# FFN tail: reordered and split final product step, with per-product hand-off to the closing sums

A Trainium2 kernel in raw Bass, reviewed for correctness before it was run.

## The reference

~~~python
import numpy as np
import jax
import jax.numpy as jnp
def _softmax(x, axis=-1):
    return jax.nn.softmax(x, axis=axis)
def _gelu(x):
    return jax.nn.gelu(x, approximate=True)
def _silu(x):
    return jax.nn.silu(x)
def _sigmoid(x):
    return jax.nn.sigmoid(x)
def _layernorm(x, axis=-1, eps=1e-5):
    m = jnp.mean(x, axis=axis, keepdims=True)
    v = jnp.var(x, axis=axis, keepdims=True)
    return (x - m) / jnp.sqrt(v + eps)
def _scatter_add(tgt, idx, src, axis=0):
    return tgt.at[idx].add(src)
def _segment_sum(src, seg, n):
    return jax.ops.segment_sum(src, seg, n)
kernel_name = 'mk_adj_ffn_d1_adj_256_5c46cc'
def setup_inputs(seed: int = 0):
    np.random.seed(seed)
    _w = jnp.asarray
    def _rec_inputs():
        import jax
        import jax.numpy as jnp
        _gk = jax.random.key(seed)
        x = -0.0002928 + 1 * jax.random.normal(jax.random.fold_in(_gk, 1), (16, 1024, 256), jnp.float32)
        _a = jax.random.bernoulli(jax.random.fold_in(_gk, 2), 0.015625, (16, 1024, 1024))
        _a = jnp.logical_or(_a, jnp.swapaxes(_a, -1, -2))
        _a = jnp.logical_or(_a, jnp.eye(1024, dtype=bool))
        adj = _a.astype(jnp.int32)
        return x, adj
    x, adj = _rec_inputs()
    def _L0_gnn_setup():
        import jax, jax.numpy as jnp
        import numpy as np
        B, N, DIN, DOUT = (16, 1024, 256, 256)
        NEG_SLOPE = 0.2
        key = jax.random.key(seed)
        k1, k2, k3, k4 = jax.random.split(key, 4)
        h = jax.random.normal(k1, (B, N, DIN), dtype=jnp.float32)
        adj_mask = jax.random.randint(k2, (B, N, N), 0, 2, dtype=jnp.int32)
        W = jax.random.normal(k3, (DOUT, DIN), dtype=jnp.float32) * (1.0 / np.sqrt(DIN))
        a = jax.random.normal(k4, (2 * DOUT,), dtype=jnp.float32) * (1.0 / np.sqrt(2 * DOUT))
        return {'h': h, 'adj_mask': adj_mask, 'W': W, 'a': a}
    _L0_gnn_all = _L0_gnn_setup()
    _L0_gnn_in = {k: v for k, v in _L0_gnn_all.items() if k in ('W', 'a', )}
    del _L0_gnn_all
    def _L0_ffn_setup():
        import jax, jax.numpy as jnp
        import numpy as np
        BN_EPS = 0.001
        def _bn(h, g, b, m, v):
            return g * (h - m) * jax.lax.rsqrt(v + BN_EPS) + b
        key = jax.random.key(seed)
        ks = jax.random.split(key, 8)
        B, F, Df = (256, 64, 256)
        E, H, D = (8, 256, 256)
        s1 = 1.0 / np.sqrt(Df)
        s2 = 1.0 / np.sqrt(H)
        return {'x': jax.random.normal(ks[0], (B, F, Df), jnp.float32), 'Wr': jax.random.normal(ks[1], (Df, E), jnp.float32) * s1, 'br': jnp.zeros((E,), jnp.float32), 'W1': jax.random.normal(ks[2], (E, Df, H), jnp.float32) * s1, 'b1': jnp.zeros((E, H), jnp.float32), 'g1': jnp.ones((E, H), jnp.float32), 'be1': jnp.zeros((E, H), jnp.float32), 'm1': jnp.zeros((E, H), jnp.float32), 'v1': jnp.ones((E, H), jnp.float32), 'W2': jax.random.normal(ks[3], (E, H, H), jnp.float32) * s2, 'b2': jnp.zeros((E, H), jnp.float32), 'g2': jnp.ones((E, H), jnp.float32), 'be2': jnp.zeros((E, H), jnp.float32), 'm2': jnp.zeros((E, H), jnp.float32), 'v2': jnp.ones((E, H), jnp.float32), 'Wo': jax.random.normal(ks[4], (E, H, D), jnp.float32) * s2, 'bo': jnp.zeros((E, D), jnp.float32)}
    _L0_ffn_all = _L0_ffn_setup()
    _L0_ffn_in = {k: v for k, v in _L0_ffn_all.items() if k in ('Wr', 'br', 'W1', 'b1', 'g1', 'be1', 'm1', 'v1', 'W2', 'b2', 'g2', 'be2', 'm2', 'v2', 'Wo', 'bo', )}
    del _L0_ffn_all
    return {
        "x": x,
        "adj": adj,
        "L0_gnn_W": _L0_gnn_in["W"],
        "L0_gnn_a": _L0_gnn_in["a"],
        "L0_ffn_Wr": _L0_ffn_in["Wr"],
        "L0_ffn_br": _L0_ffn_in["br"],
        "L0_ffn_W1": _L0_ffn_in["W1"],
        "L0_ffn_b1": _L0_ffn_in["b1"],
        "L0_ffn_g1": _L0_ffn_in["g1"],
        "L0_ffn_be1": _L0_ffn_in["be1"],
        "L0_ffn_m1": _L0_ffn_in["m1"],
        "L0_ffn_v1": _L0_ffn_in["v1"],
        "L0_ffn_W2": _L0_ffn_in["W2"],
        "L0_ffn_b2": _L0_ffn_in["b2"],
        "L0_ffn_g2": _L0_ffn_in["g2"],
        "L0_ffn_be2": _L0_ffn_in["be2"],
        "L0_ffn_m2": _L0_ffn_in["m2"],
        "L0_ffn_v2": _L0_ffn_in["v2"],
        "L0_ffn_Wo": _L0_ffn_in["Wo"],
        "L0_ffn_bo": _L0_ffn_in["bo"],
    }
def reference(x, adj, L0_gnn_W, L0_gnn_a, L0_ffn_Wr, L0_ffn_br, L0_ffn_W1, L0_ffn_b1, L0_ffn_g1, L0_ffn_be1, L0_ffn_m1, L0_ffn_v1, L0_ffn_W2, L0_ffn_b2, L0_ffn_g2, L0_ffn_be2, L0_ffn_m2, L0_ffn_v2, L0_ffn_Wo, L0_ffn_bo):
    import jax
    import jax.numpy as jnp
    def _L0_gnn_ref(h, adj_mask, W, a):
        import jax, jax.numpy as jnp
        import numpy as np
        B, N, DIN, DOUT = (16, 1024, 256, 256)
        NEG_SLOPE = 0.2
        Wh = jnp.einsum('bnd,od->bno', h, W)
        d = Wh.shape[-1]
        a1, a2 = (a[:d], a[d:])
        ei = Wh @ a1
        ej = Wh @ a2
        e = ei[:, :, None] + ej[:, None, :]
        e = jnp.where(e > 0, e, NEG_SLOPE * e)
        e = jnp.where(adj_mask == 0, -jnp.inf, e)
        alpha = jax.nn.softmax(e, axis=-1)
        alpha = jnp.where(jnp.isnan(alpha), 0.0, alpha)
        h_out = jnp.einsum('bij,bjo->bio', alpha, Wh)
        return h_out
    def _L0_ffn_ref(x, Wr, br, W1, b1, g1, be1, m1, v1, W2, b2, g2, be2, m2, v2, Wo, bo):
        import jax, jax.numpy as jnp
        import numpy as np
        BN_EPS = 0.001
        def _bn(h, g, b, m, v):
            return g * (h - m) * jax.lax.rsqrt(v + BN_EPS) + b
        feat = jnp.mean(x, axis=0)
        w = jax.nn.softmax(feat @ Wr + br, axis=-1)
        h = jnp.einsum('bfd,edh->bfeh', x, W1) + b1
        h = jax.nn.relu(_bn(h, g1, be1, m1, v1))
        h = jnp.einsum('bfeh,ehk->bfek', h, W2) + b2
        h = jax.nn.relu(_bn(h, g2, be2, m2, v2))
        y = jnp.einsum('bfeh,ehd->bfed', h, Wo) + bo
        return jnp.einsum('bfed,fe->bfd', y, w)
    x = x + _L0_gnn_ref(_layernorm(x, axis=-1), adj, L0_gnn_W, L0_gnn_a)
    x = x + _L0_ffn_ref(_layernorm(x, axis=-1), L0_ffn_Wr, L0_ffn_br, L0_ffn_W1, L0_ffn_b1, L0_ffn_g1, L0_ffn_be1, L0_ffn_m1, L0_ffn_v1, L0_ffn_W2, L0_ffn_b2, L0_ffn_g2, L0_ffn_be2, L0_ffn_m2, L0_ffn_v2, L0_ffn_Wo, L0_ffn_bo)
    return x
_drawn_inputs = setup_inputs
def setup_inputs(seed=0):
    import zlib
    import numpy as np
    out = dict(_drawn_inputs(seed))
    spreads = {'L0_ffn_br': (0.0, 0.1),
     'L0_ffn_b1': (0.0, 0.43),
     'L0_ffn_g1': (1.0, 0.2),
     'L0_ffn_be1': (0.0, 0.44),
     'L0_ffn_m1': (0.0, 0.424),
     'L0_ffn_v1': (1.0, 0.6),
     'L0_ffn_b2': (0.0, 0.308),
     'L0_ffn_g2': (1.0, 0.2),
     'L0_ffn_be2': (0.0, 0.312),
     'L0_ffn_m2': (0.0, 0.315),
     'L0_ffn_v2': (1.0, 0.6),
     'L0_ffn_bo': (0.0, 0.1)}
    factors = {}
    for name, (base, spread) in spreads.items():
        noise = np.random.default_rng([zlib.crc32(name.encode()), seed]).standard_normal(out[name].shape)
        drawn = base * np.exp(spread * noise) if base else spread * noise
        out[name] = jnp.asarray(drawn.astype(out[name].dtype))
    for name, factor in factors.items():
        out[name] = (out[name] * factor).astype(out[name].dtype)
    return out
~~~

## The kernel before

This version passed the check below.

Parts that the change does not touch are left out, as marked.

~~~python
from contextlib import ExitStack
import concourse.bass as bass
import concourse.mybir as mybir
FP32 = mybir.dt.float32
FP32R = mybir.dt.float32r
INT32 = mybir.dt.int32
ALU = mybir.AluOpType
ACT = mybir.ActivationFunctionType
AX = mybir.AxisListType
P = 128
BANK = 512
LN_EPS = 1e-5
BN_EPS = 1e-3
SLOPE = 0.2
EDGE_UNIT = 2.0 ** -64
TINY = 1e-30
DMA = 16
def wait(eng, sem, value):
    if isinstance(value, int) and value <= 0:
        return
    eng.wait_ge(sem, value)
def bits(ap):
# ... lines 23 to 27 left out
class TileNorm:
# ... lines 29 to 39 left out
    def mean_var(self, dve, n, waited):
        if not waited:
            dve.wait_ge(self.stat, self.CT * n)
        for s in range(self.CT):
# ... lines 44 to 58 left out
def program(nc, x, adj, W, a, Wr, br, W1, b1, g1, be1, m1, v1, W2, b2, g2, be2, m2, v2, Wo, bo, out):
    B, N, D = x.shape
    E = Wr.shape[1]
    KB = D // P
    TB = N // P
    CT = BANK // P
    CH = N // BANK
    assert B % 2 == 0 and D == 2 * P and CH == 2 and E == 8 and TB == 8
    x1_dram = nc.dram_tensor("x1_scratch", [CH, B, P, CT, D], FP32, kind="Internal").ap()
    w_dram = nc.dram_tensor("w_scratch", [E, CH, BANK], FP32, kind="Internal").ap()
    wo_dram = nc.dram_tensor("wo_scratch", [E, P, 2, 7, P], FP32, kind="Internal").ap()
    persistent = ExitStack()
    with persistent:
        def keep(name, shape, dt=FP32):
            return persistent.enter_context(nc.sbuf_tensor(name, shape, dt))
# ... lines 74 to 83 left out
        def keep_sem(name):
            return persistent.enter_context(nc.semaphore(name))
# ... lines 86 to 92 left out
def attention_block(nc, x, adj, W, a, W1, W2, x1_dram, ident, minus_half, ln_eps, w12_hi, w12_lo, feat_sum,
                    small_dram, small_sb, norm, ffn_x1, ffn_x1_in):
    B, N, D = x.shape
    E = W1.shape[0]
    KB, TB, CT = D // P, N // P, BANK // P
    PAIRS = B // 2
    UT = 2 * TB
    DX = D + 2
    HEADS = TB // 2
    Wr, br, bo, bn1, bn2 = small_dram
    wr_sb, br_sb, bo_sb, bn_scale, bn_shift = small_sb
    EK = E * KB
    NORM_SLOT = UT - 7
    EP = E // PAIRS
    TASKS = 2 * EP
    TASK_SLOTS = UT // TASKS
    assert E % PAIRS == 0 and UT % TASKS == 0
    ctx = ExitStack()
    with ctx:
        def sb(name, shape, dt=FP32):
            return ctx.enter_context(nc.sbuf_tensor(name, shape, dt))
        def ps(name, shape, dt=FP32):
            return ctx.enter_context(nc.psum_tensor(name, shape, dt))
        def sem(name):
            return ctx.enter_context(nc.semaphore(name))
# ... lines 118 to 164 left out
        S = {n: sem(n) for n in names}
# ... lines 166 to 190 left out
        def _(sp):
# ... lines 192 to 219 left out
            def slot(k, u, last):
                ok, t, n = tile_at(k, u, 1, last)
                if ok:
                    wait(sp, S["x1_ready"], n)
                    it = t % TB
                    sp.dma_start(x1_dram[it // CT, 2 * k + t // TB, :, it % CT, :],
# ... lines 226 to 229 left out
                if ok:
                    wait(sp, S["masked_ready"], n - 2)
                    load_adj(2 * k + t // TB, t % TB, t % 2)
                if u >= 0 and u % TASK_SLOTS == TASK_SLOTS // 2:
                    i = u // TASK_SLOTS + 1
                    if i < TASKS or not last:
                        wait(sp, S["w12_lo_ready"], k * TASKS + (i - 1))
                        load_weights(k + i // TASKS, i % TASKS)
                if last and u == NORM_SLOT - 1:
# ... lines 239 to 254 left out
        def _(pool):
# ... lines 256 to 276 left out
            def split_weights_lo(k, i):
                layer, e = task_at(k, i)
                pool.wait_ge(S["w12_hi_ready"], k * TASKS + (i + 1))
                pool.tensor_tensor(w12_lo[:, layer, e, :], w_stage[i % 2][:, :], bits(w12_hi[:, layer, e, :]),
                                   ALU.subtract).then_inc(S["w12_lo_ready"], 1)
            def slot(k, u, last):
                ok, t, n = tile_at(k, u, 2, last)
# ... lines 284 to 334 left out
        def _(pe):
# ... lines 336 to 345 left out
            def head_transpose(b, j, i, turn, first=False):
                xT, _, _ = (first_head if first else later_head)(j)
                if j == 0:
                    wait(pe, S["ej_rows_ready"], b)
                elif not first:
                    pe.wait_ge(S["wh_lo_ready"], b * TB + 2 * j)
# ... lines 352 to 377 left out
            def slot(k, u, last_pair):
# ... lines 379 to 382 left out
                if ok:
                    pe.wait_ge(S["probs_ready"], n)
                    wait(pe, S["pT_lo_ready"], n - 2)
                    for j in range(TB):
                        last = pe.transpose(pT_ps[t % 2][:, j, :], scores[t % 4][:, j * P:(j + 1) * P], ident[:, :])
# ... lines 388 to 391 left out
                if ok:
                    pe.wait_ge(S["pT_lo_ready"], n)
                    wait(pe, S["x1_ready"], n - 2)
                    i, acc = parity(t), attn_ps[:, t % 2, 0:D]
                    for j in range(TB):
# ... lines 397 to 422 left out
        def _(act):
            act.wait_ge(S["wT_ready"], 1)
            act.activation(wx[:, :, :], head_ps[:, :, 0:DX], ACT.Copy).then_inc(S["wx_ready"], 1)
            def head_hT(b, j, first=False):
                xT, hT_j, _ = (first_head if first else later_head)(j)
# ... lines 428 to 444 left out
            def split_weights_hi(k, i):
                layer, e = task_at(k, i)
                act.wait_ge(stage_in[i % 2], DMA * (k * EP + (i // 2 + 1)))
                act.activation(w12_hi[:, layer, e, :], w_stage[i % 2][:, :], ACT.Copy).then_inc(S["w12_hi_ready"], 1)
            def relu(k, u, last):
                ok, t, n = tile_at(k, u, 5, last)
                if ok:
                    act.wait_ge(S["masked_ready"], n)
                    wait(act, S["lrelu_ready"], n - 2)
                    act.activation(upper[t % 2][:, :], scores[t % 4][:, :], ACT.Relu, scale=1.0 - 1.0 / SLOPE,
                                   bias=e_cols[parity(t)][:, (t % TB) ^ 1, 0:1]).then_inc(S["upper_ready"], 1)
            def upper_half(k, u, last):
                ok, t, n = tile_at(k, u, 3, last)
                if ok:
                    act.wait_ge(S["pT_ready"], n)
                    wait(act, S["attn_ready"], n - 2)
                    act.activation(pT_hi[t % 2][:, :, :], pT_ps[t % 2][:, :, :], ACT.Copy) \
                        .then_inc(S["pT_hi_ready"], 1)
            def slot(k, u, last):
# ... lines 464 to 483 left out
                if ok:
                    act.wait_ge(S["lrelu_ready"], n)
                    act.activation(neg_max[:, c], row_max[:, c], ACT.Copy, scale=-1.0).then_inc(S["negmax_ready"], 1)
                if post:
                    act.wait_ge(S["x1_negmean_ready"], pn)
# ... lines 489 to 512 left out
        def _(dve):
# ... lines 514 to 529 left out
            def head_mean_var(b, j, waited):
                if not waited:
                    dve.wait_ge(S["xs_stat"], 2 * (b * HEADS + (j + 1)))
                for c in range(2):
                    last = dve.bn_aggr(xs_mv[:, j, 1 - c, :], xs_stats[:, j, c, :])
                last.then_inc(S["xs_mv_ready"], 1)
            def head_wh(b, j, i, first=False):
                _, _, acc = (first_head if first else later_head)(j)
                for c in range(2):
# ... lines 539 to 543 left out
                    dve.scalar_tensor_tensor(wh_lo[i][:, t, :], acc[:, 1 - c, 0:D], rstd, bits(wh_hi[i][:, t, :]),
                                             ALU.mult, ALU.subtract).then_inc(S["wh_lo_ready"], 1)
            def slot(k, u, last):
                head = head_at(k, u, last)
# ... lines 548 to 578 left out
                if ok:
                    dve.wait_ge(adj_in[t % 2], DMA * (k * (UT // 2) + (t // 2 + 1)))
                    if t % TB == 0:
                        dve.wait_ge(S["ej_rows_ready"], 2 * k + (t // TB + 1))
                    wait(dve, S["pT_ready"], n - 4)
                    dve.scalar_tensor_tensor(scores[t % 4][:, :], adj_sb[t % 2][:, :], 0.0, ej_rows[parity(t)][:, :],
                                             ALU.is_equal, ALU.add).then_inc(S["masked_ready"], 1)
                ok, t, n = tile_at(k, u, 3, last)
                if ok:
                    if stats:
                        dve.wait_ge(S["xs_stat"], 2 * ((2 * k + stats[0]) * HEADS + stats[1] + 1))
                    dve.wait_ge(S["pT_hi_ready"], n)
                    wait(dve, S["attn_ready"], n - 2)
                    dve.tensor_tensor(pT_lo[t % 2][:, :, :], pT_ps[t % 2][:, :, :], bits(pT_hi[t % 2][:, :, :]),
                                      ALU.subtract).then_inc(S["pT_lo_ready"], 1)
                if stats:
                    head_mean_var(2 * k + stats[0], stats[1], ok)
# ... lines 596 to 627 left out
            BIAS, GAMMA, BETA, MEAN, VAR = range(5)
# ... lines 629 to 645 left out
                slot(PAIRS - 1, u, True)
def ffn_block(nc, B, Wo, x1_dram, w_dram, wo_dram, out, ident, minus_half, node_table, w12_hi, w12_lo,
              wr_sb, br_sb, bo_sb, bn_scale, bn_shift, norm, x1_first, x1_first_in):
    TB, D = node_table.shape[1], node_table.shape[2]
    E, KB = wr_sb.shape[2], D // P
    CT, CH = BANK // P, TB * P // BANK
    TILES = B * CH
    NS = TILES * E
    HALF = BANK // 2
    Z1, Z2 = 4, 2
    XB = 4
    assert B >= 3 and KB == 2 and CT == 4 and CH == 2
    B12, B11, B22, B21, T1, T3, T2, T4 = range(8)
    A21, A11, A22, A12, S1, S3, S2, S4 = range(8)
    P1, P6, P2, P7, P5, P4, P3 = range(7)
    U3, U4, C22, C21, C12 = range(5)
    PRODUCTS = ((P1, A11, B11), (P2, A12, B21), (P5, S1, T1), (P7, S3, T3), (P6, S2, T2), (P3, S4, B22), (P4, A22, T4))
    OPENERS = (P1, P2, P5, P3)
    ctx = ExitStack()
    with ctx:
        def sb(name, shape, dt=FP32):
            return ctx.enter_context(nc.sbuf_tensor(name, shape, dt))
        def ps(name, banks):
            return ctx.enter_context(nc.psum_tensor(name, [P, banks, BANK], FP32))
        def sem(name):
            return ctx.enter_context(nc.semaphore(name))
        gate = [sb(f"gate_row{i}", [P, BANK]) for i in range(2)]
        wo_ops = [sb(f"wo_ops{i}", [P, 2, 7, P], FP32R) for i in range(2)]
        logits, expd, w_sb = (sb(f"gate_{n}", [P, TB, E]) for n in ("logits", "expd", "w"))
        top, total, inv = (sb(f"gate_{n}", [P, TB]) for n in ("top", "total", "inv"))
        x1_sb = [x1_first] + [sb(f"ffn_x1{i}", [P, CT, D]) for i in range(1, XB)]
        half_shift, shift = sb("ffn_half_shift", [P, CT]), sb("ffn_shift", [P, CT])
        xT_hi = [sb(f"xT_hi{i}", [P, KB, BANK], FP32R) for i in range(2)]
        xT_lo = [sb(f"xT_lo{i}", [P, KB, BANK], FP32R) for i in range(2)]
        h1 = sb("h1", [P, KB, BANK])
        h1_hi = [sb(f"h1_hi{i}", [P, KB, BANK], FP32R) for i in range(2)]
        h1_lo = [sb(f"h1_lo{i}", [P, KB, BANK], FP32R) for i in range(2)]
# ... lines 683 to 688 left out
        wo_sums = [sb("wo_sums0", [P, 8, P]), x1_sb[3][:, :, :].rearrange("p s (h d) -> p (s h) d", d=P),
                   prod[:, 0:4, :].rearrange("p q (h d) -> p (q h) d", d=P),
                   x1_sb[2][:, :, :].rearrange("p s (h d) -> p (s h) d", d=P)]
        h2_rows = g2[:, 0:4, :].rearrange("p (k n) c -> p k (n c)", k=KB)
        wT_sb = comb[0:E, 0:4, :].rearrange("e c n -> e (c n)")
        featT = w_bo = node_table
        z_ps, m_ps, turn_ps = ps("z_ps", 3), ps("m_ps", 4), ps("turn_ps", 1)
        turn = turn_ps[:, 0, :]
        z1_bank, z2_bank = (0, 1), (2, 0)
        def m_at(q):
            return m_ps[:, q // 2, (q % 2) * HALF:(q % 2 + 1) * HALF]
        x1_in = [x1_first_in] + [sem(f"ffn_x1_in{i}") for i in range(1, XB)]
        stored = [sem(f"ffn_stored{i}") for i in range(XB)]
        sums_in = [sem(f"wo_sums_in{i}") for i in range(4)]
        ops_in, ops_stored = [sem(f"wo_ops_in{i}") for i in range(2)], [sem(f"wo_ops_stored{i}") for i in range(2)]
        w_stored, gate_in = sem("w_stored"), [sem(f"gate_in{i}") for i in range(2)]
        names = """xT_psum xT_hi_ready xT_lo_ready half_shift_ready mean_rstd_ready shift_ready
            z1_ready h1_ready h1_hi_ready h1_lo_ready z2_ready relu2_ready gated_ready t13_ready t2_ready t4_ready
            h2_hi_ready h2_lo_ready step_done prod_ready comb_ready out_psum out_ready last_ready
            featT_psum featT_ready logits_psum logits_ready top_ready centred_ready exp_ready total_ready
            inv_ready w_ready wT_psum wT_ready table_psum table_ready
            wo_sum_ready wo_hi_ready wo_lo_ready""".split()
        S = {n: sem(f"ffn_{n}") for n in names}
        COMBINES = 4
        def is_step(s):
            return 0 <= s < NS
        def sums_home(e):
            return ((e - 1) % 3, (e - 1) // 3) if e else (3, 0)
        def tile_due(u, at, ahead):
            t = u // E + ahead
            return t if u % E == at and 0 <= t < TILES else None
        block = ctx.enter_context(nc.Block())
        @block.sync
        def _(sp):
            def load_sums(e):
                i, _ = sums_home(e)
                for m in range(KB):
# ... lines 726 to 735 left out
            def slot(u):
                e = u + 1
                if 0 <= e < E:
                    sp.wait_ge(S["wo_lo_ready"], e + 1)
                    sp.dma_start(wo_dram[e], bits(wo_ops[e % 2][:, :, :, :])).then_inc(ops_stored[e % 2], DMA)
                    if 1 <= e < E - 3:
                        load_sums(e + 3)
                s = u + 1
                if E <= s < NS:
                    sp.wait_ge(S["step_done"], s - 1)
                    if s < E + 2:
                        sp.wait_ge(ops_stored[s % 2], DMA * (E // 2))
                    sp.dma_start(bits(wo_ops[s % 2][:, :, :, :]), wo_dram[s % E]).then_inc(ops_in[s % 2], DMA)
                t = tile_due(u, 6, -1)
                if t is not None:
                    sp.wait_ge(S["out_ready"], 2 * (t + 1))
                    sp.dma_start(rows_out(t), x1_sb[t % XB][:, :, :]).then_inc(stored[t % XB], DMA)
                t = tile_due(u, 0, 2)
                if t is not None:
                    wait(sp, stored[t % XB], DMA * (t // XB))
                    load_x1(t)
                s = u + Z2 + 2
                if u >= -Z2 and s < NS:
                    sp.wait_ge(S["gated_ready"], s - 1)
                    load_gate(s)
            for e in range(2):
# ... lines 762 to 773 left out
            for i, h in enumerate((1, 0)):
                rows = slice(h * CT // 2, (h + 1) * CT // 2)
                sp.wait_ge(S["out_ready"], 2 * t + (i + 1))
                sp.dma_start(rows_out(t)[:, rows, :], x1_sb[t % XB][:, rows, :]).then_inc(stored[t % XB], DMA)
            for i in range(XB):
                sp.wait_ge(stored[i], DMA * (TILES // XB + (1 if i == t % XB else 0)))
            for i in range(2):
                sp.wait_ge(ops_stored[i], DMA * (E // 2))
# ... lines 782 to 801 left out
        def _(pe):
            def transpose_x(acc, d):
                for s in range(CT):
                    last = pe.transpose(acc[:, s * P:(s + 1) * P], norm.xn[:, s, d * P:(d + 1) * P], ident[:, :])
                last.then_inc(S["xT_psum"], 1)
            def transpose_y(acc, half):
                blocks = ((comb[:, C12, :], comb[:, C22, :]), (prod[:, P2, :], comb[:, C21, :]))[half]
                for s in range(CT // 2):
                    for d in range(KB):
                        last = pe.transpose(acc[:, s * D + d * P:s * D + (d + 1) * P],
                                            blocks[d][:, s * P:(s + 1) * P], ident[:, :])
                last.then_inc(S["out_psum"], 1)
            def z_layer(layer, e, m, x_hi, x_lo):
                acc = z_ps[:, (z1_bank, z2_bank)[layer][m], :]
                for k in range(KB):
                    at = slice(k * D + m * P, k * D + (m + 1) * P)
                    done = split_matmul(pe, acc, w12_hi[:, layer, e, at], w12_lo[:, layer, e, at], x_hi[:, k, :],
                                        x_lo[:, k, :], k == 0, k == KB - 1)
                done.then_inc(S[("z1_ready", "z2_ready")[layer]], 1)
            def y_layer(e, w, x_hi, x_lo):
                for q, a, t in PRODUCTS:
                    w_hi, w_lo, x = w[:, 0, a - 1, :], w[:, 1, a - 1, :], t - 1
                    pe.matmul(m_at(q), w_hi, x_hi[:, x, :], start=e == 0 and q in OPENERS, stop=False,
                              skip_group_check=True)
                    pe.matmul(m_at(q), w_hi, x_lo[:, x, :], start=False, stop=False, skip_group_check=True)
                    done = pe.matmul(m_at(q), w_lo, x_hi[:, x, :], start=False, stop=e == E - 1, skip_group_check=True)
                done.then_inc(S["step_done"], 1)
            def transpose_gate():
                pe.wait_ge(S["w_ready"], 1)
                for it in range(TB):
                    last = pe.transpose(m_ps[0:E, it // CT, (it % CT) * P:(it % CT + 1) * P], w_sb[:, it, :],
                                        ident[:, :])
                last.then_inc(S["wT_psum"], 1)
            def gate_bias():
                pe.wait_ge(S["wT_ready"], 1)
                for it in range(TB):
                    last = pe.matmul(m_ps[:, it // 2, (it % 2) * D:(it % 2 + 1) * D], wT_sb[:, it * P:(it + 1) * P],
                                     bo_sb[:, :], start=True, stop=True)
                last.then_inc(S["table_psum"], 1)
            def slot(u):
                s = u + Z2
                if is_step(s):
                    pe.wait_ge(S["h1_lo_ready"], s + 1)
                    wait(pe, S["relu2_ready"], 2 * s - 1)
                    z_layer(1, s % E, 0, h1_hi[s % 2], h1_lo[s % 2])
                    if is_step(s + 1):
# ... lines 848 to 855 left out
                for d in range(KB):
                    t = tile_due(u, 1 + d, 1)
                    if t is not None and u >= 0:
                        pe.wait_ge(norm.xn_ready, t + 1)
                        if d == 0:
                            wait(pe, S["out_ready"], 2 * (t - 2))
                        else:
                            pe.wait_ge(S["xT_lo_ready"], 2 * t + 1)
                        transpose_x(turn, d)
                for h in range(2):
                    t = tile_due(u, 3 + h, -1)
                    if t is not None:
                        pe.wait_ge(S["comb_ready"], COMBINES * (t + 1))
                        if h == 0:
                            wait(pe, S["xT_lo_ready"], 2 * min(t + 3, TILES))
                        else:
                            pe.wait_ge(S["out_ready"], 2 * t + 1)
                        transpose_y(turn, h)
                s = u
                if is_step(s):
                    pe.wait_ge(S["h2_lo_ready"], s + 1)
                    if s < E:
                        pe.wait_ge(S["wo_lo_ready"], s + 1)
                    else:
                        pe.wait_ge(ops_in[s % 2], DMA * (s // 2 - E // 2 + 1))
                    if s == 0:
                        pe.wait_ge(S["table_ready"], 1)
                    elif s % E == 0:
                        pe.wait_ge(S["prod_ready"], 2 * (s // E))
                    y_layer(s % E, wo_ops[s % 2], h2_hi[s % 2], h2_lo[s % 2])
                s = u + Z1
                if is_step(s):
                    i = (s // E) % 2
                    if s % E == 0:
                        pe.wait_ge(S["xT_lo_ready"], 2 * (s // E + 1))
                    wait(pe, S["relu2_ready"], 2 * (s - 1))
                    wait(pe, S["h1_ready"], 2 * (s - 1) + 1)
                    z_layer(0, s % E, 0, xT_hi[i], xT_lo[i])
                    wait(pe, S["h1_ready"], 2 * s)
                    z_layer(0, s % E, 1, xT_hi[i], xT_lo[i])
            transpose_x(turn, 0)
            transpose_x(z_ps[:, 2, :], 1)
            for it in range(TB):
                for d in range(KB):
                    at = (it * KB + d) * P
                    last = pe.transpose(m_ps[:, at // BANK, at % BANK:at % BANK + P],
                                        node_table[:, it, d * P:(d + 1) * P], ident[:, :])
            last.then_inc(S["featT_psum"], 1)
# ... lines 904 to 912 left out
            for i, (h, acc) in enumerate(((1, turn), (0, z_ps[:, 2, :]))):
                pe.wait_ge(S["last_ready"], (5, 8)[i])
                transpose_y(acc, h)
        @block.scalar
        def _(act):
            def upper_x(acc, t, d):
                act.wait_ge(S["xT_psum"], 2 * t + (d + 1))
                act.activation(xT_hi[t % 2][:, d, :], acc, ACT.Copy).then_inc(S["xT_hi_ready"], 1)
            def normalise(t, half):
                act.wait_ge(S["shift_ready"], t)
                wait(act, S["xT_psum"], 2 * t)
                for s in range(half * CT // 2, (half + 1) * CT // 2):
                    last = act.activation(norm.xn[:, s, :], x1_sb[t % XB][:, s, :], ACT.Identity,
# ... lines 926 to 930 left out
                act.activation(wT_sb, m_ps[0:E, 0:2, :].rearrange("e k c -> e (k c)"), ACT.Copy) \
                    .then_inc(S["wT_ready"], 1)
            def copy_gate_bias():
                act.wait_ge(S["table_psum"], 1)
                for i in range(2):
                    last = act.activation(w_bo[:, i * CT:(i + 1) * CT, :].rearrange("p t d -> p (t d)"),
                                          m_ps[:, 2 * i:2 * i + 2, :].rearrange("p k c -> p (k c)"), ACT.Copy)
                last.then_inc(S["table_ready"], 1)
            def bn_relu(dst, src, layer, e, m):
                col = slice(e * KB + m, e * KB + m + 1)
                return act.activation(dst, src, ACT.Relu, bias=bn_shift[layer][:, col], scale=bn_scale[layer][:, col])
            def first_relu(s, m):
                if is_step(s):
                    act.wait_ge(S["z1_ready"], 2 * s + (m + 1))
                    wait(act, S["h1_lo_ready"], s)
                    bn_relu(h1[:, m, :], z_ps[:, z1_bank[m], :], 0, s % E, m).then_inc(S["h1_ready"], 1)
            def second_upper(s):
                if is_step(s):
                    act.wait_ge(S["t4_ready"], s + 1)
                    wait(act, S["step_done"], s - 1)
                    act.activation(h2_hi[s % 2][:, :, :], g2[:, 1:8, :], ACT.Copy).then_inc(S["h2_hi_ready"], 1)
            def weight_upper(e):
                act.wait_ge(S["wo_sum_ready"], 4 * (e + 1))
                wait(act, S["step_done"], e - 1)
                wait(act, ops_stored[e % 2], DMA * (e // 2))
                act.activation(wo_ops[e % 2][:, 0, :, :], wo_sums[sums_home(e)[0]][:, 1:8, :], ACT.Copy) \
                    .then_inc(S["wo_hi_ready"], 1)
            def slot(u):
                first_relu(u + Z1 - 1, 1)
                s = u + Z2
                if is_step(s):
                    wait(act, S["gated_ready"], s)
                    for m in range(KB):
                        act.wait_ge(S["z2_ready"], 2 * s + (m + 1))
                        bn_relu(h2[:, m, :], z_ps[:, z2_bank[m], :], 1, s % E, m).then_inc(S["relu2_ready"], 1)
                s = u + Z1 - 1
                if is_step(s):
                    act.wait_ge(S["h1_ready"], 2 * (s + 1))
                    wait(act, S["z2_ready"], 2 * (s - 1))
                    act.activation(h1_hi[s % 2][:, :, :], h1[:, :, :], ACT.Copy).then_inc(S["h1_hi_ready"], 1)
                if u == -2:
                    copy_gate()
# ... lines 973 to 978 left out
                if t is not None and u >= 0 and t < TILES - 1:
                    act.wait_ge(S["step_done"], E * (t + 1))
                    wait(act, S["out_psum"], 2 * t)
                    act.activation(prod[:, 0:4, :].rearrange("p q c -> p (q c)"),
                                   m_ps[:, 0:2, :].rearrange("p k c -> p (k c)"), ACT.Copy).then_inc(S["prod_ready"], 1)
                for d in range(KB):
                    t = tile_due(u, 1 + d, 1)
# ... lines 986 to 1008 left out
        def _(dve):
# ... lines 1010 to 1013 left out
            def add_out(acc, t, half):
                rows = x1_sb[t % XB][:, half * CT // 2:(half + 1) * CT // 2, :].rearrange("p s d -> p (s d)")
                dve.tensor_tensor(rows, acc, rows, ALU.add).then_inc(S["out_ready"], 1)
            def residual(t, half):
                dve.wait_ge(norm.xn_ready, t + 1)
# ... lines 1019 to 1023 left out
            def combine(t, part):
                def put(dst, left, right):
                    dve.tensor_tensor(dst, left, right, ALU.add).then_inc(S["comb_ready"], 1)
                if part == 0:
                    dve.wait_ge(S["prod_ready"], 2 * (t + 1))
                    put(prod[:, P6:P6 + 2, :], spread(prod[:, P1, :]), prod[:, P6:P6 + 2, :])
                    dve.wait_ge(S["comb_ready"], COMBINES * t + 1)
                    put(comb[:, U3:U3 + 2, :], spread(prod[:, P6, :]), prod[:, P7:P7 + 2, :])
                else:
                    dve.wait_ge(S["comb_ready"], COMBINES * t + 2)
                    put(comb[:, C22:C22 + 2, :], spread(comb[:, U3, :]), prod[:, P5:P5 + 2, :])
                    put(comb[:, C12, :], comb[:, U4, :], prod[:, P3, :])
            def weight_sums(e):
# ... lines 1037 to 1039 left out
                for dst, left, right, op in ((S1, A21, A22, ALU.add), (S3, A21, A11, ALU.subtract),
                                             (S2, S1, A11, ALU.subtract), (S4, A12, S2, ALU.subtract)):
                    if dst == S2:
                        dve.wait_ge(S["wo_sum_ready"], done + 1)
                    if dst == S4:
                        dve.wait_ge(S["wo_sum_ready"], done + 3)
                    dve.tensor_tensor(s[:, dst, :], s[:, left, :], s[:, right, :], op).then_inc(S["wo_sum_ready"], 1)
            def weight_lower(e):
                dve.wait_ge(S["wo_hi_ready"], e + 1)
                dve.tensor_tensor(wo_ops[e % 2][:, 1, :, :], wo_sums[sums_home(e)[0]][:, 1:8, :],
                                  bits(wo_ops[e % 2][:, 0, :, :]), ALU.subtract).then_inc(S["wo_lo_ready"], 1)
            def slot(u):
                if u == -2:
# ... lines 1053 to 1057 left out
                for i in range(2):
                    t = tile_due(u, i, -1)
                    if t is not None:
                        combine(t, i)
                    t = tile_due(u, 2 + i, 1)
                    if t is not None and u >= 0:
                        lower_x(turn, t, i)
                    t = tile_due(u, 4 + i, -1)
                    if t is not None:
                        dve.wait_ge(S["out_psum"], 2 * t + (i + 1))
                        add_out(turn, t, i)
                    t = tile_due(u, 4 + i, 1)
                    if t is not None and u >= 0:
                        residual(t, i)
                for i in range(2):
                    t = tile_due(u, 2 + i, 2)
                    if t is not None:
                        norm.statistics(dve, x1_sb[t % XB], x1_in[t % XB], t // XB + 1, range(2 * i, 2 * i + 2))
                s = u + Z2 - 1
                if is_step(s):
                    dve.wait_ge(S["h2_hi_ready"], s + 1)
                    dve.wait_ge(S["t4_ready"], s + 1)
                    dve.tensor_tensor(h2_lo[s % 2][:, :, :], g2[:, 1:8, :], bits(h2_hi[s % 2][:, :, :]), ALU.subtract) \
                        .then_inc(S["h2_lo_ready"], 1)
                s = u + Z2
                if is_step(s):
                    dve.wait_ge(gate_in[s % 2], DMA * (s // 2 + 1))
                    dve.wait_ge(S["relu2_ready"], 2 * (s + 1))
                    wait(dve, S["h2_lo_ready"], s)
                    dve.tensor_tensor(h2_rows, h2[:, :, :], gate[s % 2][:, :].unsqueeze(1).to_broadcast([P, KB, BANK]),
                                      ALU.mult).then_inc(S["gated_ready"], 1)
                s = u + Z1 - 1
                if is_step(s):
                    dve.wait_ge(S["h1_hi_ready"], s + 1)
                    dve.tensor_tensor(h1_lo[s % 2][:, :, :], h1[:, :, :], bits(h1_hi[s % 2][:, :, :]), ALU.subtract) \
                        .then_inc(S["h1_lo_ready"], 1)
                s = u + Z2
                if is_step(s):
                    dve.wait_ge(S["gated_ready"], s + 1)
                    dve.tensor_tensor(g2[:, T1:T1 + 2, :], spread(g2[:, B12, :]), g2[:, B11:B11 + 2, :],
                                      ALU.subtract).then_inc(S["t13_ready"], 1)
                    dve.wait_ge(S["t13_ready"], s + 1)
                    dve.tensor_tensor(g2[:, T2, :], g2[:, B22, :], g2[:, T1, :], ALU.subtract) \
                        .then_inc(S["t2_ready"], 1)
                    dve.wait_ge(S["t2_ready"], s + 1)
                    dve.tensor_tensor(g2[:, T4, :], g2[:, B21, :], g2[:, T2, :], ALU.subtract) \
                        .then_inc(S["t4_ready"], 1)
                t = tile_due(u, 4, 2)
                if t is not None:
                    norm.mean_var(dve, t + 1, False)
                t = tile_due(u, E - 1, 0)
                if t is not None and t < TILES - 1:
                    dve.wait_ge(S["step_done"], E * (t + 1))
                    wait(dve, S["out_psum"], 2 * t)
                    dve.tensor_copy(prod[:, P5:P3 + 1, :].rearrange("p q c -> p (q c)"),
                                    m_ps[:, 2:4, :].rearrange("p k c -> p (k c)")[:, 0:3 * HALF]) \
                        .then_inc(S["prod_ready"], 1)
                if 2 <= u + 1 < E:
                    weight_lower(u + 1)
            def softmax():
# ... lines 1118 to 1124 left out
                dve.tensor_tensor(logits[:, :, :], expd[:, :, :], top[:, :].unsqueeze(2).to_broadcast([P, TB, E]),
                                  ALU.subtract).then_inc(S["centred_ready"], 1)
                dve.wait_ge(S["exp_ready"], 1)
                dve.tensor_reduce(total[:, :], expd[:, :, :], AX.X, ALU.add).then_inc(S["total_ready"], 1)
# ... lines 1129 to 1131 left out
                dve.tensor_tensor(w_sb[:, :, :], expd[:, :, :], inv[:, :].unsqueeze(2).to_broadcast([P, TB, E]),
                                  ALU.mult).then_inc(S["w_ready"], 1)
            for d, acc in enumerate((turn, z_ps[:, 2, :])):
                lower_x(acc, 0, d)
            norm.statistics(dve, x1_sb[1], x1_in[1], 1)
            for e in range(2):
                weight_sums(e)
            slot(-Z1)
            softmax()
            for u in range(1 - Z1, NS):
                if u == 0:
                    dve.wait_ge(S["table_ready"], 1)
                    for i in range(2):
                        residual(0, i)
                slot(u)
            def last_sum(dst, left, q):
                dve.tensor_tensor(dst, left, m_at(q), ALU.add).then_inc(S["last_ready"], 1)
            t = TILES - 1
            dve.wait_ge(S["step_done"], NS)
            dve.wait_ge(S["out_psum"], 2 * t)
            dve.tensor_copy(prod[:, P1, :], m_at(P1)).then_inc(S["last_ready"], 1)
            dve.wait_ge(S["last_ready"], 1)
            last_sum(prod[:, P6, :], prod[:, P1, :], P6)
            last_sum(prod[:, P2, :], prod[:, P1, :], P2)
            dve.wait_ge(S["last_ready"], 2)
            last_sum(comb[:, U3, :], prod[:, P6, :], P7)
            dve.wait_ge(S["last_ready"], 4)
            last_sum(comb[:, C21, :], comb[:, U3, :], P4)
            last_sum(comb[:, C22, :], comb[:, U3, :], P5)
            last_sum(comb[:, U4, :], prod[:, P6, :], P5)
            dve.wait_ge(S["last_ready"], 7)
            last_sum(comb[:, C12, :], comb[:, U4, :], P3)
            for i, (h, acc) in enumerate(((1, turn), (0, z_ps[:, 2, :]))):
                dve.wait_ge(S["out_psum"], 2 * t + (i + 1))
                add_out(acc, t, h)
def n_par(t):
    return t % 2
INPUTS = ["x", "adj", "L0_gnn_W", "L0_gnn_a", "L0_ffn_Wr", "L0_ffn_br",
          "L0_ffn_W1", "L0_ffn_b1", "L0_ffn_g1", "L0_ffn_be1", "L0_ffn_m1", "L0_ffn_v1",
          "L0_ffn_W2", "L0_ffn_b2", "L0_ffn_g2", "L0_ffn_be2", "L0_ffn_m2", "L0_ffn_v2", "L0_ffn_Wo", "L0_ffn_bo"]
def kernel(**inputs):
    import numpy as np
    import concourse.bacc as bacc
    from concourse.bass_utils import run_bass_kernel_spmd
    nc = bacc.Bacc("TRN2", target_bir_lowering=False, num_devices=1)
    arrays, args = {}, []
    for name in INPUTS:
        array = np.ascontiguousarray(inputs[name])
        arrays[f"in_{name}"] = array
        args.append(nc.dram_tensor(f"in_{name}", array.shape, mybir.dt.from_np(array.dtype), kind="ExternalInput").ap())
    args.append(nc.dram_tensor("out", arrays["in_x"].shape, FP32, kind="ExternalOutput").ap())
# ... lines 1183 to 1186 left out
~~~

## The change

The last Strassen-style step of the FFN should overlap its operand preparation, its matmuls and the closing sums, which previously ran one after another. The seven operand blocks of that step are split into the three plain blocks and the four T blocks, so that PE can start P1, P2 and P3 before the T blocks are ready. The products run in `LAST_ORDER`, and each one but P5 signals `product_done`. DVE can then copy and add every product but P3, which it reads last, as soon as it is complete, and it waits for `step_done` only for P5.

~~~diff
--- before.py
+++ after.py
@@ -660,8 +660,9 @@
     P1, P6, P2, P7, P5, P4, P3 = range(7)
     U3, U4, C22, C21, C12 = range(5)
     PRODUCTS = ((P1, A11, B11), (P2, A12, B21), (P5, S1, T1), (P7, S3, T3), (P6, S2, T2), (P3, S4, B22), (P4, A22, T4))
     OPENERS = (P1, P2, P5, P3)
+    LAST_ORDER = (0, 1, 5, 4, 3, 6, 2)
     ctx = ExitStack()
     with ctx:
         def sb(name, shape, dt=FP32):
             return ctx.enter_context(nc.sbuf_tensor(name, shape, dt))
@@ -703,9 +704,9 @@
         ops_in, ops_stored = [sem(f"wo_ops_in{i}") for i in range(2)], [sem(f"wo_ops_stored{i}") for i in range(2)]
         w_stored, gate_in = sem("w_stored"), [sem(f"gate_in{i}") for i in range(2)]
         names = """xT_psum xT_hi_ready xT_lo_ready half_shift_ready mean_rstd_ready shift_ready
             z1_ready h1_ready h1_hi_ready h1_lo_ready z2_ready relu2_ready gated_ready t13_ready t2_ready t4_ready
-            h2_hi_ready h2_lo_ready step_done prod_ready comb_ready out_psum out_ready last_ready
+            h2_hi_ready h2_lo_ready step_done prod_ready comb_ready out_psum out_ready last_ready product_done
             featT_psum featT_ready logits_psum logits_ready top_ready centred_ready exp_ready total_ready
             inv_ready w_ready wT_psum wT_ready table_psum table_ready
             wo_sum_ready wo_hi_ready wo_lo_ready""".split()
         S = {n: sem(f"ffn_{n}") for n in names}
@@ -817,15 +818,19 @@
                     at = slice(k * D + m * P, k * D + (m + 1) * P)
                     done = split_matmul(pe, acc, w12_hi[:, layer, e, at], w12_lo[:, layer, e, at], x_hi[:, k, :],
                                         x_lo[:, k, :], k == 0, k == KB - 1)
                 done.then_inc(S[("z1_ready", "z2_ready")[layer]], 1)
-            def y_layer(e, w, x_hi, x_lo):
-                for q, a, t in PRODUCTS:
+            def y_layer(e, w, x_hi, x_lo, final):
+                for q, a, t in PRODUCTS if not final else [PRODUCTS[i] for i in LAST_ORDER]:
+                    if final and t == T2:
+                        pe.wait_ge(S["h2_lo_ready"], NS + 1)
                     w_hi, w_lo, x = w[:, 0, a - 1, :], w[:, 1, a - 1, :], t - 1
                     pe.matmul(m_at(q), w_hi, x_hi[:, x, :], start=e == 0 and q in OPENERS, stop=False,
                               skip_group_check=True)
                     pe.matmul(m_at(q), w_hi, x_lo[:, x, :], start=False, stop=False, skip_group_check=True)
                     done = pe.matmul(m_at(q), w_lo, x_hi[:, x, :], start=False, stop=e == E - 1, skip_group_check=True)
+                    if final and q != P5:
+                        done.then_inc(S["product_done"], 1)
                 done.then_inc(S["step_done"], 1)
             def transpose_gate():
                 pe.wait_ge(S["w_ready"], 1)
                 for it in range(TB):
@@ -881,9 +886,9 @@
                     if s == 0:
                         pe.wait_ge(S["table_ready"], 1)
                     elif s % E == 0:
                         pe.wait_ge(S["prod_ready"], 2 * (s // E))
-                    y_layer(s % E, wo_ops[s % 2], h2_hi[s % 2], h2_lo[s % 2])
+                    y_layer(s % E, wo_ops[s % 2], h2_hi[s % 2], h2_lo[s % 2], s == NS - 1)
                 s = u + Z1
                 if is_step(s):
                     i = (s // E) % 2
                     if s % E == 0:
@@ -945,11 +950,14 @@
                     wait(act, S["h1_lo_ready"], s)
                     bn_relu(h1[:, m, :], z_ps[:, z1_bank[m], :], 0, s % E, m).then_inc(S["h1_ready"], 1)
             def second_upper(s):
                 if is_step(s):
-                    act.wait_ge(S["t4_ready"], s + 1)
-                    wait(act, S["step_done"], s - 1)
-                    act.activation(h2_hi[s % 2][:, :, :], g2[:, 1:8, :], ACT.Copy).then_inc(S["h2_hi_ready"], 1)
+                    parts = ((0, 3), (3, 7)) if s == NS - 1 else ((0, 7),)
+                    for a, b in parts:
+                        act.wait_ge(S["gated_ready" if b == 3 else "t4_ready"], s + 1)
+                        wait(act, S["step_done"], s - 1)
+                        act.activation(h2_hi[s % 2][:, a:b, :], g2[:, 1 + a:1 + b, :], ACT.Copy) \
+                            .then_inc(S["h2_hi_ready"], 1)
             def weight_upper(e):
                 act.wait_ge(S["wo_sum_ready"], 4 * (e + 1))
                 wait(act, S["step_done"], e - 1)
                 wait(act, ops_stored[e % 2], DMA * (e // 2))
@@ -1074,12 +1082,13 @@
                     if t is not None:
                         norm.statistics(dve, x1_sb[t % XB], x1_in[t % XB], t // XB + 1, range(2 * i, 2 * i + 2))
                 s = u + Z2 - 1
                 if is_step(s):
-                    dve.wait_ge(S["h2_hi_ready"], s + 1)
-                    dve.wait_ge(S["t4_ready"], s + 1)
-                    dve.tensor_tensor(h2_lo[s % 2][:, :, :], g2[:, 1:8, :], bits(h2_hi[s % 2][:, :, :]), ALU.subtract) \
-                        .then_inc(S["h2_lo_ready"], 1)
+                    for i, (a, b) in enumerate(((0, 3), (3, 7)) if s == NS - 1 else ((0, 7),)):
+                        dve.wait_ge(S["h2_hi_ready"], s + 1 + i)
+                        dve.wait_ge(S["t4_ready"], s + 1)
+                        dve.tensor_tensor(h2_lo[s % 2][:, a:b, :], g2[:, 1 + a:1 + b, :], bits(h2_hi[s % 2][:, a:b, :]),
+                                          ALU.subtract).then_inc(S["h2_lo_ready"], 1)
                 s = u + Z2
                 if is_step(s):
                     dve.wait_ge(gate_in[s % 2], DMA * (s // 2 + 1))
                     dve.wait_ge(S["relu2_ready"], 2 * (s + 1))
@@ -1146,18 +1155,23 @@
                 slot(u)
             def last_sum(dst, left, q):
                 dve.tensor_tensor(dst, left, m_at(q), ALU.add).then_inc(S["last_ready"], 1)
             t = TILES - 1
-            dve.wait_ge(S["step_done"], NS)
             dve.wait_ge(S["out_psum"], 2 * t)
+            dve.wait_ge(S["product_done"], 1)
             dve.tensor_copy(prod[:, P1, :], m_at(P1)).then_inc(S["last_ready"], 1)
             dve.wait_ge(S["last_ready"], 1)
+            dve.wait_ge(S["product_done"], 2)
+            last_sum(prod[:, P2, :], prod[:, P1, :], P2)
+            dve.wait_ge(S["product_done"], 4)
             last_sum(prod[:, P6, :], prod[:, P1, :], P6)
-            last_sum(prod[:, P2, :], prod[:, P1, :], P2)
-            dve.wait_ge(S["last_ready"], 2)
+            dve.wait_ge(S["last_ready"], 3)
+            dve.wait_ge(S["product_done"], 5)
             last_sum(comb[:, U3, :], prod[:, P6, :], P7)
             dve.wait_ge(S["last_ready"], 4)
+            dve.wait_ge(S["product_done"], 6)
             last_sum(comb[:, C21, :], comb[:, U3, :], P4)
+            dve.wait_ge(S["step_done"], NS)
             last_sum(comb[:, C22, :], comb[:, U3, :], P5)
             last_sum(comb[:, U4, :], prod[:, P6, :], P5)
             dve.wait_ge(S["last_ready"], 7)
             last_sum(comb[:, C12, :], comb[:, U4, :], P3)
~~~

## The check

The check is the build for the chip, then a run in the instruction-level simulator with its race detector on. The run must end, and the outputs must be finite and agree with the reference within bounds. The ways it can end:

A. it passes
B. a data race: two accesses to the same memory (SBUF, PSUM or DRAM) that nothing orders, a PSUM bank conflict among them
C. a semaphore race: a wait that different increments can meet, or an increment or clear that is not ordered with a wait and can change what the wait sees
D. deadlock or hang: instructions wait on each other for ever, whether the build finds the cycle, the simulator stops, or the run times out
E. NaN or inf turns up in an output or on the way
F. wrong values: finite, but they differ from the reference by more than the check allows
G. a read of memory that was never written or still holds another tile's data, or an access out of bounds
H. the build refuses the kernel: no space, an operand or instruction that the hardware rules do not allow, or a check of the builder such as low-precision accumulation
I. the chip stops the program with an error

## The review, before the run

**PSUM banks of `m_ps` (greatest risk).** `m_at(q)` puts two products in each 2 KiB bank: `m_ps[:, q // 2, (q % 2) * HALF:...]`. With `P1, P6, P2, P7, P5, P4, P3 = range(7)`:
- bank 0 holds P1 and P6
- bank 1 holds P2 and P7
- bank 2 holds P5 and P4
- bank 3 holds P3

`LAST_ORDER` runs P1, P2, P3, P6, P7, P4, P5. `product_done` therefore reads 1 to 6 after the first six, and P5 raises `step_done`.

Before the change, DVE waited `step_done >= NS` ahead of any read, so PE had left all four banks. Now three DVE reads may meet a PE write in the same bank:
- After `product_done >= 1`, `dve.tensor_copy(prod[:, P1, :], m_at(P1))` reads bank 0. PE still has P6 to write there.
- After `product_done >= 2`, the P2 sum reads bank 1. PE still has P7 to write there.
- After `product_done >= 6`, the C21 sum reads P4 in bank 2. P5, the very next product, writes that bank.

No PE wait covers these reads. The only new PE wait is `pe.wait_ge(S["h2_lo_ready"], NS + 1)` before P6. DVE raises that semaphore in slot NS-2, earlier in its program than the P1 copy, so it does not order the copy before P6. PE first waits on `last_ready` in the closing transposes, after all seven products.

The overlap is also real in time. If the T blocks arrive late, which is the case the split serves, the second `h2_lo` part releases P6 on PE, and the P1 copy is DVE's next datapath instruction. P4's signal likewise releases DVE just as PE starts P5.

The byte ranges are disjoint, but that does not help. The Trainium skill's PSUM page says that a TensorE write and a VectorE access to one bank and quadrant collide even at disjoint columns, and that guarding must be per bank. All 128 partitions take part here. The regular drain respects this: ACT takes banks 0–1, DVE takes banks 2–3, both after `step_done`, and PE waits `prod_ready`.

**`h2_hi_ready` and `h2_lo_ready` counts.** Steps 0 to NS-2 give NS-1 increments, and the last step gives two, ending at NS+1. DVE waits NS and then NS+1 on `h2_hi_ready`. PE waits `s + 1` = NS and then NS+1 on `h2_lo_ready`. These agree, and each semaphore has one incrementing engine.

**Operand split.** `x = t - 1` maps B11, B22, B21 to 0, 1, 2 and the T blocks to 3..6. P1, P2 and P3 use only 0..2. The wait at `t == T2` precedes P6, and P7, P4 and P5 follow it. Safe.

**ACT's early part.** It reads `g2[:, 1:4, :]`, which the gate multiply wrote and `gated_ready` signals. DVE only reads those blocks while forming the T blocks. The `step_done >= s - 1` wait still protects `h2_hi[s % 2]`. Safe.

**Accumulation flags.** The last step has e = 7, so every `start` is False and the reordering clears no bits. Each group's third matmul carries `stop`. Safe.

**Closing sums.** `last_ready` now counts P1, P2, P6, U3, C21, C22, U4, C12. U3 waits 3, C21 and C22 come after 4, and C12 waits 7. PE's thresholds 5 and 8 still cover (P2, C21) and (C12, C22). The arithmetic is unchanged.

**Deadlock.** DVE forms T4 without waiting for ACT's first part, and PE needs nothing from the closing sums until its products are done. No cycle.

**Space.** One semaphore and no buffers are added; the FFN block's own list is about 60.

The least trusted place is the set of early `m_at` reads: P1 beside P6, P2 beside P7, P4 beside P5. The kernel would pass only if PSUM were checked by byte address alone.

A 12%, B 81%, C 2%, D 1%, E 0.5%, F 1.5%, G 0.5%, H 0.5%, I 1%.

Forecast: B.

## The result

The version failed with a data race.

~~~text
PsumBankConflict: PSUM bank conflict (core 0): PE WRITE(m_ps) and the earlier DVE READ(m_ps) both use PSUM bank 3, partitions 0-31, and nothing orders them: the earlier instruction is DVE instruction #3424 and engine PE is only synchronized with DVE instructions through #3423. Two engines may not access one 2048-byte PSUM bank within the same 32-partition quadrant at the same time, reads included and whether or not their bytes overlap (here partitions 0-127 on DVE and 0-127 on PE): the bank is one single-ported RAM per partition and the hardware does not arbitrate. On trn2 the NEFF runs to completion and NRT reports TRAINIUM_NC_ERROR_TYPE_PSUM_COLLISION (NRT_EXEC_COMPLETED_WITH_ERR, code 1004), a colliding read can return corrupted data and a colliding Activation or DVE write is mostly dropped; measured for every pairing of a PE write, an Activation read or write and a DVE read or write in one block, clean across quadrants and across banks. Order the two with a semaphore wait, or put them on different banks. (neuron-cc's scheduler fences such pairs, in a pass concourse does not run; Tile serializes the accesses to each PSUM bank.)
Prior Instruction I-29864 : DVE TensorCopy wait:S[ffn_product_done]>=1 out=[dt.float32@products_set:[[1792, 128], [1, 256]]] in=[dt.float32@m_ps_set:[[2048, 128], [1, 256]]]  update:S[ffn_last_ready]++1
Current Instruction I-20026 :  PE Matmult wait:S[ffn_h2_lo_ready]>=257 out=[dt.float32@m_ps_set+256:[[2048, 128], [1, 256]]] in=[dt.float32r@h2_hi1_set+1280:[[1792, 128], [1, 256]], dt.float32r@wo_ops1_set+640:[[1792, 128], [1, 128]]] start_tensor_calc=False stop_tensor_calc=False tile_size=(128, 128) tile_position=(0, 0) 
~~~

## The repair

A later version passed the same check. Against the failing version:

~~~diff
--- before.py
+++ after.py
@@ -1151,32 +1151,29 @@
                 if u == 0:
                     dve.wait_ge(S["table_ready"], 1)
                     for i in range(2):
                         residual(0, i)
                 slot(u)
             def last_sum(dst, left, q):
                 dve.tensor_tensor(dst, left, m_at(q), ALU.add).then_inc(S["last_ready"], 1)
             t = TILES - 1
             dve.wait_ge(S["out_psum"], 2 * t)
-            dve.wait_ge(S["product_done"], 1)
+            dve.wait_ge(S["product_done"], 4)
             dve.tensor_copy(prod[:, P1, :], m_at(P1)).then_inc(S["last_ready"], 1)
             dve.wait_ge(S["last_ready"], 1)
-            dve.wait_ge(S["product_done"], 2)
+            last_sum(prod[:, P6, :], prod[:, P1, :], P6)
+            dve.wait_ge(S["product_done"], 5)
             last_sum(prod[:, P2, :], prod[:, P1, :], P2)
-            dve.wait_ge(S["product_done"], 4)
-            last_sum(prod[:, P6, :], prod[:, P1, :], P6)
-            dve.wait_ge(S["last_ready"], 3)
-            dve.wait_ge(S["product_done"], 5)
+            dve.wait_ge(S["last_ready"], 2)
             last_sum(comb[:, U3, :], prod[:, P6, :], P7)
             dve.wait_ge(S["last_ready"], 4)
-            dve.wait_ge(S["product_done"], 6)
+            dve.wait_ge(S["step_done"], NS)
             last_sum(comb[:, C21, :], comb[:, U3, :], P4)
-            dve.wait_ge(S["step_done"], NS)
             last_sum(comb[:, C22, :], comb[:, U3, :], P5)
             last_sum(comb[:, U4, :], prod[:, P6, :], P5)
             dve.wait_ge(S["last_ready"], 7)
             last_sum(comb[:, C12, :], comb[:, U4, :], P3)
             for i, (h, acc) in enumerate(((1, turn), (0, z_ps[:, 2, :]))):
                 dve.wait_ge(S["out_psum"], 2 * t + (i + 1))
                 add_out(acc, t, h)
 def n_par(t):
     return t % 2
~~~

## Why

**What changed.** Before the change, DVE waited `dve.wait_ge(S["step_done"], NS)` ahead of every read of `m_ps` in the closing sums. All seven products of the last step were finished by then, and PE had no more writes to those banks. The failing version replaced most of that single wait with `product_done` thresholds for single products, but six of the seven products share a bank in pairs.

`m_at(q)` picks bank `q // 2`, and `P1, P6, P2, P7, P5, P4, P3 = range(7)`. So P1 and P6 are the two halves of one bank, P2 and P7 of the next, P5 and P4 of the third.

**The reported pair.** `LAST_ORDER` runs P1, P2, P3, P6, P7, P4, P5, so P1's third matmul makes `product_done` 1. That releases `dve.tensor_copy(prod[:, P1, :], m_at(P1))`, the tool's TensorCopy with `wait:S[ffn_product_done]>=1`, which reads `m_ps` from offset 0.

P6 is still to come. Its first matmul waits only on `pe.wait_ge(S["h2_lo_ready"], NS + 1)`. With 16 batches, 2 chunks and 8 experts NS is 256, hence the printed `>=257`. It writes `m_ps_set+256`, the other half of the same bank. The tool calls it bank 3, which fits `z_ps` taking the three banks before `m_ps`.

The 257th increment of `h2_lo_ready` comes from DVE's second `h2_lo` subtract in slot NS-2, earlier in DVE's program than the copy. It therefore orders PE after that subtract and not after the copy. This is the tool's "only synchronized with DVE instructions through #3423", with the copy as #3424. `product_done` puts the read after P1's write; nothing puts P6's write after the read.

**Two more pairs by reading.** The P2 sum, released at `product_done` 2, reads the bank P7 has yet to write. The C21 sum, released at 6, reads P4 while P5 comes next in that bank. The tool stopped at the first conflict, so it does not confirm these.

**What the repair does.** Each read now waits for the last writer of its bank:
- `dve.wait_ge(S["product_done"], 4)` before the P1 copy means P1 and P6 are both done.
- `dve.wait_ge(S["product_done"], 5)` before the P2 sum means P2 and P7 are done. The U3 sum, which reads P7, follows it.
- `dve.wait_ge(S["step_done"], NS)` now stands before the C21 sum, so P4 and P5 are done.

P3 has its bank to itself and is read after `step_done`. The closing transposes write `turn` and `z_ps`, not `m_ps`. The missing orders are therefore supplied, and the repair is a cure and not a silencing of the check.

Moving the P6 sum ahead of the P2 sum lets it start at 4, one product sooner than behind the P2 sum's new wait for 5; bank safety does not need it. The drop of the U3 wait from `last_ready` 3 to 2 follows from that swap. PE's thresholds 5 and 8 still cover the same blocks. The PE reorder, the operand split and the `product_done` increments are untouched, and the passing version keeps them.

**Not settled.** No timing is shown, so how much overlap survives is unknown. The repair changes all three places at once. No run shows whether changing the first alone would have moved the report to P2 against P7.

## On a chip

Yes, if the copy and the P6 matmuls overlap in time: the Trainium skill's PSUM page measures a TensorE write against a VectorE access in one bank and quadrant, and it reports `PSUM_COLLISION` with status 1004 and mostly wrong data in colliding reads, disjoint columns included. A wrong P1 would spread through the sums into the last tile's output. This rests on that page and the tool's message; this kernel was not run on a chip.

## The review in hindsight

The review was right, in both letter and place. The deciding step was to map the product numbers through `q // 2` and find P1 beside P6 in one bank. It then asked what holds P6 back, and found that `pe.wait_ge(S["h2_lo_ready"], NS + 1)` is met by a DVE instruction that precedes the copy. The tool's message names that wait and that pair.

Its first listed place was the one reported. The other two, P2 beside P7 and P4 beside P5, were not reported, but the repair moves the waits at both. It also cleared the `h2_hi_ready` and `h2_lo_ready` counts, the operand split and the accumulation flags, and the passing version leaves those lines as they were. No real flaw shows.

## What to carry to other kernels

When one wait for a whole group of matmuls is split into a wait per product, map every product to its 2 KiB PSUM bank. A read of one half must be ordered against the writes to the other half, because two engines may not access one bank and quadrant at the same time, even at disjoint columns. For each read, check every access to that bank by another engine, earlier and later: either the read waits for that access to complete, or that access waits for the read to complete. A semaphore raised by the reading engine before the read does not order that read.
